# A change to a kernel

A Trainium2 kernel in raw Bass. Each change is traced through the code before it is run; then its result is given, and at the end why.

## The inputs

From the reference program:

~~~python
kernel_name = 'mk_adaln_ffn_d1_seqx_r8_3cc887'
~~~

The reference program's inputs, by name, type and shape:

~~~text
x: float32 [4, 256, 128]
cond_64: float32 [4, 64]
mask_BxS_bf1: bool [4, 256]
L0_cond_g_norm: float32 [128]
L0_cond_Wq: float32 [128, 1024]
L0_cond_Wkv: float32 [128, 128]
L0_cond_q_scale: float32 [64]
L0_cond_k_scale: float32 [64]
L0_cond_null_attn_bias: float32 [16]
L0_cond_w0: float32 [1, 128]
L0_cond_b0: float32 [128]
L0_cond_g0: float32 [128]
L0_cond_w1: float32 [128, 128]
L0_cond_b1: float32 [128]
L0_cond_g1: float32 [128]
L0_cond_w2: float32 [128, 16]
L0_cond_b2: float32 [16]
L0_cond_Wout: float32 [1024, 128]
L0_cond_g_out: float32 [128]
L0_ffn_n1_w: float32 [128]
L0_ffn_n2_w: float32 [128]
L0_ffn_wq: float32 [128, 128]
L0_ffn_wk: float32 [128, 128]
L0_ffn_wv: float32 [128, 128]
L0_ffn_wo: float32 [128, 128]
L0_ffn_qn_w: float32 [8]
L0_ffn_kn_w: float32 [8]
L0_ffn_gate_w: float32 [4, 128]
L0_ffn_e0_up: float32 [256, 128]
L0_ffn_e0_down: float32 [128, 256]
L0_ffn_e1_w1: float32 [256, 128]
L0_ffn_e1_w2: float32 [256, 128]
L0_ffn_e1_down: float32 [128, 256]
L0_ffn_e2_l1: float32 [256, 128]
L0_ffn_e2_l2: float32 [256, 256]
L0_ffn_e2_l3: float32 [256, 256]
L0_ffn_e2_l4: float32 [128, 256]
L0_ffn_e3_down: float32 [128, 128]
L0_ffn_e3_up: float32 [256, 128]
L0_ffn_e3_out: float32 [128, 256]
~~~

## The kernel

This version passes the check below. Parts that the changes do not touch are left out, as marked.

~~~python
import math
from contextlib import ExitStack
import concourse.bass as bass
from concourse import mybir
F32 = mybir.dt.float32
BF16 = mybir.dt.bfloat16
U8 = mybir.dt.uint8
ALU = mybir.AluOpType
ACT = mybir.ActivationFunctionType
AX = mybir.AxisListType
P = 128
B, S, D = 4, 256, 128
T = S // P
H, DH = 16, 64
M = H // 2
HD = D // H
HID = 256
E = 4
OFF = 32
DN = D - OFF
KEYS = S + 1
EARLY, LATE = slice(P + 1, KEYS), slice(1, P + 1)
GT = 3 * P
TW = GT + S
EPS = 1.1920929e-07
FAR = 1e30
ROOM = 60.0
C_GN, C_N1, C_N2, C_QS, C_KS, C_NULL, C_QN, C_KN = range(8)
C_ALL = C_KN + 4
R_GO, R_W0, R_B0, R_G0, R_B1, R_G1 = (D * i for i in range(6))
# ... lines 31 to 37 stand in the diff
A_ALL = A_O + M * D
W_QKV = 0
W_O = W_QKV + 3 * D
W_G = W_O + DN
W_E0 = W_G + E
W_E11 = W_E0 + HID
W_E12 = W_E11 + HID
W_L1 = W_E12 + HID
W_L2 = W_L1 + HID
W_L3 = W_L2 + 2 * HID
W_D3 = W_L3 + 2 * HID
W_U3 = W_D3 + D
W_DN = W_U3 + HID
# ... lines 51 to 67 left out
    count, last, found = {"act": 0, "dve": 0}, {}, {}
    for unit, pair, reader in PAIRS:
        count[reader] += 1
        found[unit] = (pair, reader, count[reader], last.get(pair))
        last[pair] = (reader, count[reader])
    return found
PAIR = pair_reads()
def adaln_ffn(nc, x_d, cols_d, rows_d, small_d, mask_d, null_d, wa_d, wb_d, out_d):
    with ExitStack() as ctx:
        def sb(name, shape, dt=F32):
            return ctx.enter_context(nc.sbuf_tensor(name, shape, dt))
        def ps(name, shape):
            return ctx.enter_context(nc.psum_tensor(name, shape, F32))
        def sem(name):
# ... lines 82 to 87 stand in the diff
        small = sb("small", [H, 2])
        mask_u8 = sb("mask_u8", [P, B, 3], U8)
        mask = sb("mask", [P, B, 3])
        wa = sb("wa", [P, A_ALL])
        wb = sb("wb", [P, W_ALL])
        ident = sb("ident", [P, P])
        sum_rows = sb("sum_rows", [P, 4, 32])
        later = sb("later", [P, P])
        minus_half = sb("minus_half", [P, H])
        ln_eps = sb("ln_eps", [P, B * T])
        rms_eps = sb("rms_eps", [P, 4])
        zeros = sb("zeros", [P, S])
        shift1 = sb("shift1", [P, 4])
# ... lines 101 to 115 left out
        eb0 = sb("eb0", [P, 2, M, S])
        eb1 = sb("eb1", [P, 2, M, P])
        ebx = sb("ebx", [2, 2, M, 2])
# ... lines 119 to 136 left out
        qt = sb("qt", [P, B, M, S])
        spread = sb("spread", [P, M, S])
        kvt = sb("kvt", [P, B, 3, 2 * DH])
        vn = kvt[:, :, :, DH:2 * DH]
        probs = sb("probs", [P, 6, 1024])
        pb = [probs[:, i] for i in range(6)]
        px = sb("px", [P, 2, 2, P])
        px_heads = px[:].rearrange("p b q (r x) -> p b x r q", x=32)
        o_raw = sb("o_raw", [P, M, S])
        on = sb("on", [P, M, S])
        ob = [o_raw, on]
        qsq = [o_raw[:, 4 * i:4 * (i + 1)].rearrange("p m i -> p (m i)").rearrange("p (h d) -> p h d", h=H) for i in range(2)]
        qn = [spread[:, 4 * i:4 * (i + 1)].rearrange("p m i -> p (m i)") for i in range(2)] + [pb[4], pb[5]]
        xb = on[:, 0:B, :]
        xk = probs[:, 0:2, :].rearrange("p a c -> p (a c)")[:, 0:B * KEYS].rearrange("p (b j) -> p b j", b=B)
# ... lines 152 to 157 stand in the diff
        x2 = sb("x2", [P, B * T, D])
        sq_x = scratch[:]
        sum_sq = sb("sum_sq", [P, 4])
        ve_rms = sb("ve_rms", [P, 4])
        rs_rms = sb("rs_rms", [P, 4])
        hT2 = sb("hT2", [P, S])
        s64 = sb("s64", [P, T, 2 * H])
        v64 = sb("v64", [P, T, 2 * H])
        l64 = sb("l64", [P, T, 2 * H])
        r64 = sb("r64", [P, T, 2 * H])
        n64 = sb("n64", [P, 2, T, 2 * H])
        i64 = sb("i64", [P, T, 2 * H])
# ... lines 170 to 196 left out
        h3b = on[:, 3:5, :]
        th1 = on[:, 5:7, :]
        si1 = spread[:, 0:2, :]
        banks = ps("banks", [P, 4096])
        sc = banks[:, 0:2048]
        oa = banks[:, 2048:3072]
        tm = banks[:, 3072:4096]
        zb = tm[:, 0:512]
        mb = tm[:, 512:1024]
        names = """ld_x ld_cols ld_rows ld_small ld_mask ld_wa ld_wb
            ld_null xc_late consts zeroed cleared warm_ready mask_ready shifts pos_ready
            bias_dve bias_pool bias_var bias_rstd bias_tanh_in bias_tanh bias_turn_in bias_turned bias_hT bias_mm1 bias_mm2
# ... lines 209 to 215 stand in the diff
            masks_ready ops_turned pair_act pair_dve qk2_chunk pv2_done o2_evac o2_turned rz2_ready ao_turned
            aoT_ready wo_done x3_done
                        f_stat f_var f_rstd f_ready f_turned xfT_ready gate_done lg_ready gate_w xs_ready gates
            gate_exp res_part u_done u_act silu_a h1_ready down_done stored""".split()
        s = {n: sem(n) for n in names}
        block = ctx.enter_context(nc.Block())
        def spread_from(dram, b, e):
            src = dram[b, e]
            return bass.AP(tensor=src.tensor, offset=src.offset, ap=[[0, DH], [1, M * S]])
        def tiles(a, b):
            return a[:, bass.ds(T * b, T)]
        def quarter(a, h):
# ... lines 228 to 238 left out
        def _(sp):
            sp.dma_start(x[:], x_d.rearrange("(n p) d -> p n d", p=P)).then_inc(s["ld_x"], 16)
            sp.dma_start(rows[:], bass.AP(tensor=rows_d.tensor, offset=0, ap=[[0, P], [1, R_ALL]])).then_inc(s["ld_rows"], 16)
            sp.dma_start(cols[:], cols_d).then_inc(s["ld_cols"], 16)
            sp.dma_start(small[:], small_d).then_inc(s["ld_small"], 16)
            sp.dma_start(wa[:], wa_d).then_inc(s["ld_wa"], 16)
            sp.dma_start(mask_u8[:], mask_d).then_inc(s["ld_mask"], 16)
            sp.dma_start(kvt[P - 1:P, :, 0], bass.AP(tensor=null_d.tensor, offset=0, ap=[[2 * DH, 1], [0, B], [1, 2 * DH]])).then_inc(s["ld_null"], 16)
            sp.dma_start(wb[:], wb_d).then_inc(s["ld_wb"], 16)
            sp.wait_ge(s["table_ready"], 1)
            sp.dma_start(table_d, table[:]).then_inc(s["table_stored"], 16)
            sp.wait_ge(s["table_stored"], 16)
            for g in range(2):
                for e in range(2):
                    src = bass.AP(tensor=table_d.tensor, offset=(8 * g + e) * TW + 1, ap=[[1, P], [2 * TW, 4], [1, S]])
                    sp.dma_start(eb0[:, e, 4 * g:4 * g + 4], src).then_inc(s[f"windows_loaded_{g}"], 16)
            src = bass.AP(tensor=table_d.tensor, offset=P, ap=[[TW, 1], [TW, 2], [2 * TW, M], [1, P]])
            sp.dma_start(eb1[P - 1:P], src).then_inc(s["bias_loaded"], 16)
            for e in range(2):
                for k in range(2):
                    src = bass.AP(tensor=table_d.tensor, offset=e * TW + P - 1, ap=[[2 * TW, 1], [2 * TW, M], [1, 1]])
                    sp.dma_start(ebx[k:k + 1, e, :, 1 - k:2 - k], src, allow_slow_non_contiguous=True).then_inc(s["bias_loaded"], 16)
            for g in range(2):
# ... lines 262 to 268 stand in the diff
                sp.wait_ge(s["zinv_stored"], 64 * (b + 1))
                if b:
                    sp.wait_ge(s["on_ready"], b)
                for e in range(2):
                    sp.dma_start(spread[DH * e:DH * (e + 1)].rearrange("p m i -> p (m i)"), spread_from(zinv_d, b, e)).then_inc(s["zinv_spread"], 16)
            with sp.Fori(0, B) as b:
                sp.wait_ge(s["res_part"], T * E * (b + 1))
                sp.dma_start(out_d.rearrange("(b n p) d -> p b n d", p=P, n=T)[:, b], tiles(x, b)).then_inc(s["stored"], 16)
            sp.wait_ge(s["stored"], 16 * B)
        @block.gpsimd
        def _(pool):
            n = [0]
            def step(ins):
# ... lines 282 to 291 left out
            step(pool.memset(xk[:, :, S:KEYS], 0.0))
# ... lines 293 to 300 left out
            def rstd(var, eps, ve_, out, ready, done, count, base):
                pool.wait_ge(ready, base + 1)
                pool.tensor_tensor(ve_, var, eps[:, 0:var.shape[1]], ALU.add).then_inc(count, 1)
# ... lines 304 to 313 left out
            def keys_input(h):
                pool.wait_ge(s["xb_ready"], h + 1)
                pool.tensor_copy(xk[:, T * h:T * (h + 1), 0:S], xb[:, T * h:T * (h + 1), S - 1::-1]).then_inc(s["xk_ready"], 1)
# ... lines 317 to 321 left out
            def newton(i, ss, r, steps, out, done):
# ... lines 323 to 325 left out
                root_step(pool.tensor_scalar(steps[0], steps[1], -0.5, 1.5, ALU.mult, ALU.add))
# ... lines 327 to 340 left out
            for t in range(1, 4):
                query_newton(t)
            newton(3, kss[:].rearrange("p b t -> p (b t)"), kroot[1][:], (kroot[2][:], kroot[3][:]), kin[:].rearrange("p b t -> p (b t)"), s["kinv_ready"])
            query_newton(4)
            pool.wait_ge(s["kv_read"], 5)
            pool.wait_ge(s["qinv_ready"], 5)
            for e in range(2):
                r = slice(DH * e, DH * (e + 1))
                pool.tensor_copy(kx[r, :, e], kT[r, :, 0:P + 1:P]).then_inc(s["kx_ready"], 1)
            pool.wait_ge(s["kx_ready"], 2)
            query_newton(5)
            later_windows(0)
            query_newton(6)
# ... lines 354 to 361 stand in the diff
            def rstd_of_y(b):
                rstd(mv[:, :, 1], ln_eps, ve[:], rs[:], s["y_stat"], s["y_rstd"], s["y_var"], b)
            def rstd_of_x2(b):
                rstd(sum_sq[:, 0:T], rms_eps, ve_rms[:, 0:T], rs_rms[:, 0:T], s["r_stat"], s["r_rstd"], s["r_var"], b)
            def values_cleared(buf, n):
                pool.memset(buf, 0.0).then_inc(s["v2_zeroed"], 1)
                pool.wait_ge(s["v2_zeroed"], n)
                return pool.memset(buf.rearrange("p b t h d -> p (b t h) d")[:, :, HD:HD + 1], 1.0)
            pool.tensor_copy(ident_bf[:], ident[:])
            pool.tensor_copy(later_bf[:], later[:])
            values_cleared(v2_late[:], 1).then_inc(s["masks_ready"], 1)
            pool.wait_ge(s["qk_chunk"], 6)
            values_cleared(v2_early, 2).then_inc(s["v2_cleared"], 1)
# ... lines 375 to 386 left out
            for h in range(2):
                rstd(sum_sq[:], rms_eps, ve_rms[:], rs_rms[:], s["f_stat"], s["f_rstd"], s["f_var"], h)
                pool.wait_ge(s["x3_done"], 2 * (h + 1))
                pool.tensor_tensor(quarter(x, h), quarter(x, h), quarter(x2, h), ALU.add).then_inc(s["xs_ready"], 1)
# ... lines 391 to 394 left out
        def _(act):
            nc_ = nc.scalar
            def bias_tanh(layer):
                act.wait_ge(s["bias_tanh_in"], layer + 1)
                nc_.activation(ht, hb, ACT.Tanh, scale=0.5).then_inc(s["bias_tanh"], 1)
            def bias_table():
                act.wait_ge(s["bias_top"], 1)
                act.wait_ge(s["cleared"], 1)
                nc_.activation(table[:, P - 1:P - 1 + S], mb[0:H, S:2 * S], ACT.Exp, bias=top[:, 3:4])
                nc_.activation(null_row, zeros[0:H, :], ACT.Exp, bias=top[:, 0:1]).then_inc(s["table_ready"], 1)
            def centred(h):
                act.wait_ge(s["shift_x_ready"], h + 1)
                for t in range(4 * h, 2 + 6 * h):
                    nc_.activation(xc[:, t], x[:, t], ACT.Identity, bias=shift_x[:, t:t + 1], scale=rs_x[:, t:t + 1]).then_inc(s["xc_ready"], 1)
            def keys_values_out(h):
                act.wait_ge(s["kv_proj"], h + 1)
                nc_.copy(kvt[0:P - 1, T * h:T * (h + 1), 0], halves(zb[0:P - 1], T)[:, :, 0:P])
                nc_.copy(kvt[:, T * h:T * (h + 1), 1], halves(zb, T)[:, :, P:S]).then_inc(s["kv_read"], 1)
            def extra_keys_values_out():
                act.wait_ge(s["kv_proj"], 4)
                act.wait_ge(s["cleared"], 1)
                nc_.copy(kvt[0:2, :, 2], zb[0:2].rearrange("p (b c) -> p b c", b=B)).then_inc(s["kv_read"], 1)
            def keys_out(h):
# ... lines 418 to 423 stand in the diff
                nc_.activation(ksq, kvt[:].rearrange("p b t c -> p (b t) c")[:, :, 0:DH], ACT.Square).then_inc(s["ksq_ready"], 1)
            def root(i, ss, ready, count, log, out):
                act.wait_ge(s[ready], count)
                nc_.activation(log, ss, ACT.Ln).then_inc(s["root_ln"], 1)
                act.wait_ge(s["root_ln"], i + 1)
                nc_.activation(out, log, ACT.Exp, scale=-0.5).then_inc(s["root_exp"], 1)
            def query_root(t):
                root(t - (t < 4), qss[:, t], "qss_ready", t + 1, qroot[0][:, t], qroot[1][:, t])
            def query_squares(t):
                act.wait_ge(s["q_proj"], t + 1)
                if t > 1:
                    act.wait_ge(s["qss_raw"], t - 1)
                nc_.activation(qsq[t % 2], slot(t).rearrange("p (h d) -> p h d", h=H), ACT.Square).then_inc(s["qsq_ready"], 1)
            def queries_out(t):
                act.wait_ge(s["q_turned"], t + 1)
                b, i = divmod(t, T)
                nc_.copy(qt[:, b, :, P * i:P * (i + 1)], halves(tm, M)).then_inc(s["qt_ready"], 1)
            nc_.preload_act_table(ACT.Tanh)
# ... lines 442 to 446 left out
            keys_values_out(0)
            bias_tanh(1)
            nc_.preload_act_table_set("natural_log_exp_and_others")
            query_root(1)
            query_squares(2)
            keys_values_out(1)
            bias_table()
            query_squares(3)
            query_root(2)
            keys_out(0)
            extra_keys_values_out()
            key_norms()
# ... lines 459 to 464 stand in the diff
            queries_out(0)
            query_squares(6)
            query_root(5)
            queries_out(1)
            query_squares(7)
            query_root(6)
            queries_out(2)
            query_root(7)
            queries_out(3)
            act.wait_ge(s["kinv_ready"], 1)
            def qkv_read(b):
                act.wait_ge(s["qkv_done"], b + 1)
# ... lines 477 to 479 left out
                nc_.copy(v2[b][:, :, :, 0:HD], group[:, :, 2 * D:3 * D].rearrange("p t (h d) -> p t h d", d=HD))
                if b > 1:
                    act.wait_ge(s["qkn_ready"], b - 1)
                nc_.copy(qk_raw[:, b % 2], group[:, :, 0:2 * D])
                if b:
                    act.wait_ge(s["s64_ready"], b)
                nc_.activation(sq2, group[:, :, 0:2 * D], ACT.Square).then_inc(s["pair_act"], 1)
            def head_roots(b):
                act.wait_ge(s["s64_ready"], b + 1)
                nc_.activation(l64[:], v64[:], ACT.Ln).then_inc(s["ln_done"], 1)
                act.wait_ge(s["ln_done"], b + 1)
                if b:
                    act.wait_ge(s["qkn_ready"], b)
                nc_.activation(r64[:], l64[:], ACT.Exp, scale=-0.5).then_inc(s["r64_ready"], 1)
            def weights(b, c):
                act.wait_ge(s["qk_chunk"], 6 * b + c + 1)
                if b:
                    act.wait_ge(s["z_done"], 2 * b - 1 + c // 3)
                k = c % 3 // 2
                nc_.activation(pb[c], sc[:, 1024 * (c % 2):1024 * (c % 2 + 1)], ACT.Exp,
                               bias=key_shift[:, b, k:k + 1], scale=kin[:, b, k:k + 1]).then_inc(s["exp_done"], 1)
            def extra_weights(b):
# ... lines 502 to 507 stand in the diff
                act.wait_ge(s["pv_done"], 2 * b + g + 1)
                if b > 1:
                    act.wait_ge(s["y_done"], b - 1)
                nc_.copy(ob[b % 2][:, 4 * g:4 * g + 4], halves(oa, 4)).then_inc(s["o_evac"], 1)
            for c in range(4):
                weights(0, c)
                queries_out(4 + c)
            extra_weights(0)
            for b in range(B):
                if b:
                    weights(b, 2)
                if b == 3:
# ... lines 520 to 532 left out
            def chunk2(b, n, i):
# ... lines 534 to 536 left out
                nc_.activation(pb[2 * (0, 2, 1)[n] + i], pair_of(("s", b, n, i)), ACT.Exp, bias=shift2[:, 3:4]).then_inc(s["pair_act"], 1)
            def evacuate2(b):
# ... lines 539 to 541 left out
                nc_.copy(o2s, zb).then_inc(s["o2_evac"], 1)
            def turned(b):
                act.wait_ge(s["ao_turned"], b + 1)
                nc_.copy(aoT[:], mb[:, 0:S]).then_inc(s["aoT_ready"], 1)
# ... lines 546 to 561 left out
            def unit(b, n, out, func=ACT.Gelu, scale=1.0, width=512):
                act.wait_ge(s["u_done"], 8 * b + n + 1)
                src = sc[:, 512 * (n % 4):512 * (n % 4) + width]
                nc_.activation(out, src if width < 512 else halves(src, 2), func, scale=scale).then_inc(s["u_act"], 1)
# ... lines 566 to 575 left out
            nc_.preload_act_table(ACT.Gelu)
# ... lines 577 to 585 left out
        def _(dve):
# ... lines 587 to 601 left out
            def bias_norm(layer, gain):
# ... lines 603 to 606 left out
                v.tensor_tensor(hb, hb, row(gain)[:, None, :].to_broadcast([P, T, D]), ALU.mult).then_inc(s["bias_tanh_in"], 1)
            def bias_silu(layer):
                dve.wait_ge(s["bias_tanh"], layer + 1)
                v.scalar_tensor_tensor(hb, ht, 1.0, hb, ALU.add, ALU.mult).then_inc(s["bias_turn_in"], 1)
# ... lines 611 to 617 left out
            def key_sums():
                dve.wait_ge(s["ksq_ready"], 1)
                part = kss[:].rearrange("p b t -> p (b t)")
                v.tensor_reduce(part[:, :, None], ksq, AX.X, ALU.add).then_inc(s["kss_raw"], 1)
                dve.wait_ge(s["kss_raw"], 1)
                v.tensor_scalar(part, part, 1e-24, None, ALU.max).then_inc(s["kss_ready"], 1)
            def query_sums(t):
                dve.wait_ge(s["qsq_ready"], t + 1)
                v.tensor_reduce(qss[:, t, :, None], qsq[t % 2], AX.X, ALU.add).then_inc(s["qss_raw"], 1)
                dve.wait_ge(s["qss_raw"], t + 1)
                v.tensor_scalar(qss[:, t], qss[:, t], 1e-24, None, ALU.max).then_inc(s["qss_ready"], 1)
            def queries_scaled(t):
# ... lines 630 to 632 left out
                v.tensor_tensor(qn[t % 4].rearrange("p (h d) -> p h d", h=H), slot(t).rearrange("p (h d) -> p h d", h=H),
                                qin[:, t, :, None].to_broadcast([P, H, DH]), ALU.mult).then_inc(s["qn_ready"], 1)
# ... lines 635 to 642 left out
            def x_shifts(h):
                dve.wait_ge(s["x_rstd"], h + 1)
                q = slice(4 * h, 4 * (h + 1))
# ... lines 646 to 648 left out
            def bias_first():
                dve.wait_ge(s["ld_rows"], 16)
                dve.wait_ge(s["pos_ready"], 1)
                for t in range(T):
                    last = v.scalar_tensor_tensor(hb[:, t], row(R_W0), pos[:, t:t + 1], row(R_B0), ALU.mult, ALU.add)
                step(last)
                bias_stats()
            def bias_second():
                dve.wait_ge(s["bias_mm1"], 1)
                step(v.tensor_tensor(hb, halves(mb[:, S:2 * S], T), row(R_B1)[:, None, :].to_broadcast([P, T, D]), ALU.add))
# ... lines 659 to 667 left out
            def shifts():
                dve.wait_ge(s["ld_mask"], 16)
                v.tensor_copy(mask[:], mask_u8[:]).then_inc(s["mask_ready"], 1)
                for sh, (rq, rk, width), bound in ((shift1, (R_QS, R_KS, DH), 8.0), (shift2, (R_QN, R_KN, HD), HD ** 0.5)):
# ... lines 672 to 675 left out
                    v.tensor_scalar(sh[:, 3:4], sh[:, 2:3], -bound, ROOM, ALU.mult, ALU.add)
                v.scalar_tensor_tensor(gain2[:], cols[:, C_QN:C_QN + 1].to_broadcast([P, 4]), HD ** -0.5, cols[:, C_KN:C_KN + 4], ALU.mult, ALU.mult)
                dve.wait_ge(s["mask_ready"], 1)
                v.tensor_scalar(key_shift[:], mask[:], -1.0, FAR, ALU.add, ALU.mult)
                step(v.scalar_tensor_tensor(qk_scale[:], cols[:, C_QS:C_QS + 1], 8.0, cols[:, C_KS:C_KS + 1], ALU.mult, ALU.mult))
                v.tensor_scalar(key_shift[:], key_shift[:], shift1[:, 3:4], None, ALU.add)
                v.tensor_scalar(kT[:, :, S:KEYS], cols[:, C_NULL:C_NULL + 1][:, None, :].to_broadcast([P, B, 1]), qk_scale[:, 0:1], None,
# ... lines 683 to 723 left out
            def square_sums(first, n, stat):
                part = x2[:, first:first + n]
                v.tensor_tensor(sq_x[:, 0:n], part, part, ALU.mult).then_inc(s["sq_x_ready"], 1)
                n_sq[0] += 1
                dve.wait_ge(s["sq_x_ready"], n_sq[0])
                v.tensor_reduce(sum_sq[:, 0:n, None], sq_x[:, 0:n], AX.X, ALU.add).then_inc(stat, 1)
            def over_rms(first, n, ready):
                v.tensor_tensor(xc[:, first:first + n], x2[:, first:first + n], rs_rms[:, 0:n, None].to_broadcast([P, n, D]),
# ... lines 732 to 741 left out
            def head_sums(b):
                dve.wait_ge(s["pair_act"], PAIR["p", b][2])
                v.tensor_reduce(s64[:], sq2.rearrange("p t (h d) -> p t h d", d=HD), AX.X, ALU.add).then_inc(s["s64_raw"], 1)
                dve.wait_ge(s["s64_raw"], b + 1)
                v.tensor_scalar(v64[:], s64[:], 1.0 / HD, EPS, ALU.mult, ALU.add).then_inc(s["s64_ready"], 1)
            def head_norms(b):
# ... lines 748 to 752 left out
                v.scalar_tensor_tensor(i64[:], n64[:, 1], 1.5, r64[:], ALU.add, ALU.mult).then_inc(s["newton"], 1)
# ... lines 754 to 756 left out
                for w in range(2):
                    last = v.tensor_tensor(qkn[:, w].rearrange("p t (h d) -> p t h d", d=HD), qk_raw[:, b % 2, :, D * w:D * (w + 1)].rearrange("p t (h d) -> p t h d", d=HD),
                                           i64[:, :, H * w:H * (w + 1), None].to_broadcast([P, T, H, HD]), ALU.mult)
                last.then_inc(s["qkn_ready"], 1)
            def operands_out(b):
                dve.wait_ge(s["ops_turned"], b + 1)
                turned, dst = pair_of(("t", b)), operands[b % 2]
                v.tensor_copy(dst[:, 0:S], turned[:, 0:S])
                v.tensor_tensor(halves(dst[:, S:5 * S], 4), turned[:, None, S:2 * S].to_broadcast([P, 4, S]),
                                gain2[:, :, None].to_broadcast([P, 4, S]), ALU.mult).then_inc(s["pair_dve"], 1)
            def weigh(b, c):
                g, k = divmod(c, 3)
                dve.wait_ge(s["exp_done"], 6 * b + c + 1)
# ... lines 770 to 773 left out
                v.tensor_tensor(p, p, w, ALU.mult).then_inc(s["mult_done"], 1)
            def weigh_extra(b):
                dve.wait_ge(s["px_exp"], b + 1)
                part = px_heads[0:2, b % 2, 0:4]
                v.tensor_tensor(part, part, ebx[:].rearrange("k e (g r) q -> k (e g) r q", g=2), ALU.mult).then_inc(s["px_ready"], 1)
            def inverse_sums(b):
                dve.wait_ge(s["z_done"], 2 * b + 2)
                v.tensor_scalar(zmx[:], zb[:, 0:S], 1e-37, None, ALU.max).then_inc(s["zmax_done"], 1)
# ... lines 782 to 795 left out
            def scaled_y(b):
# ... lines 797 to 801 left out
                v.tensor_tensor(tiles(x2, b), yn[:], row(R_GO)[:, None, :].to_broadcast([P, T, D]), ALU.mult).then_inc(s["x2_done"], 1)
# ... lines 803 to 842 left out
            def weighted_outputs(b):
# ... lines 844 to 847 left out
                v.tensor_tensor(ao[:].rearrange("p t (h d) -> p t h d", h=H), view[:, :, :, 0:HD],
                                rz2[:].to_broadcast([P, T, H, HD]), ALU.mult).then_inc(s["pair_dve"], 1)
            def add_attention(b):
                dve.wait_ge(s["wo_done"], b + 1)
                v.tensor_tensor(tiles(x2, b)[:, :, OFF:D], tiles(x2, b)[:, :, OFF:D],
                                halves(mb[:, 0:T * DN], T), ALU.add).then_inc(s["x3_done"], 1)
# ... lines 854 to 873 left out
            def gate_exponents(h):
# ... lines 875 to 880 left out
                gate(v.tensor_tensor(num, clean, quarter(g1[0], h)[:, :, None].to_broadcast([P, NT, E]), ALU.subtract))
            def gate_weights(h):
# ... lines 883 to 886 left out
                gate(v.tensor_reduce(more, prob, AX.X, ALU.add))
                gate(v.reciprocal(inverse, more))
                gate(v.tensor_tensor(sel, prob, inverse[:, :, None].to_broadcast([P, NT, E]), ALU.mult))
                mine = sel[:, :, :, None].to_broadcast([P, NT, E, E])
                other = sel[:, :, None, :].to_broadcast([P, NT, E, E])
                before = tri[:, None, :, :].to_broadcast([P, NT, E, E])
# ... lines 893 to 895 left out
                gate(v.tensor_tensor(equal, greater, ties, ALU.add))
                gate(v.tensor_reduce(num, equal, AX.X, ALU.add))
                gate(v.scalar_tensor_tensor(clean, num, 2.0, sel, ALU.is_lt, ALU.mult))
                gate(v.tensor_reduce(total, clean, AX.X, ALU.add))
                gate(v.tensor_scalar(more, total, 1e-8, None, ALU.add))
                gate(v.reciprocal(inverse, more))
                gate(v.tensor_tensor(wts, clean, inverse[:, :, None].to_broadcast([P, NT, E]), ALU.mult))
                gate(v.tensor_scalar(wts[:, :, 1:2], wts[:, :, 1:2], 0.5, None, ALU.mult))
            wts = ga[4]
            def silu_expert(b):
                dve.wait_ge(s["u_act"], 7 * b + 5)
                v.scalar_tensor_tensor(si1, th1, 1.0, halves(sc[:, 0:512], 2), ALU.add, ALU.mult).then_inc(s["silu_a"], 1)
# ... lines 908 to 911 left out
            def add_experts(b):
                for t in range(T):
                    dve.wait_ge(s["down_done"], 2 * b + t + 1)
                    for i in range(E):
                        dst = x[:, T * b + t, OFF:D]
                        last = v.scalar_tensor_tensor(dst, oa[:, 512 * t + DN * i:512 * t + DN * (i + 1)],
                                                      wts[:, T * b + t, i:i + 1], dst, ALU.mult, ALU.add)
                        last.then_inc(s["res_part"], 1)
                        dve.wait_ge(s["res_part"], T * E * b + E * t + i + 1)
            def add_singly(b):
                for n in range(T * E):
                    t, j = divmod(n, E)
                    i = (0, 1, 3, 2)[j]
                    dst = x[:, T * b + t, OFF:D]
                    dve.wait_ge(s["down_done"], T * 2 + T * E * (b - 2) + n + 1)
                    v.scalar_tensor_tensor(dst, product_bank(n), wts[:, T * b + t, i:i + 1], dst, ALU.mult, ALU.add).then_inc(s["res_part"], 1)
# ... lines 928 to 978 left out
        def _(pe):
            mm, turn = nc.tensor.matmul, nc.tensor.transpose
# ... lines 981 to 984 left out
                last.then_inc(s["bias_turned"], 1)
            def keys_values(h):
                pe.wait_ge(s["xk_ready"], h + 1)
                if h:
                    pe.wait_ge(s["kv_read"], 1)
                for b in range(T * h, T * (h + 1)):
                    out = zb[:, S * (b % 2):S * (b % 2 + 1)]
                    mm(out[:, 0:P], xk[:, b, EARLY], wa[:, A_KV:A_KV + 2 * DH], start=True, stop=True)
                    last = mm(out[:, P:S], xk[:, b, LATE], wa[:, A_KV:A_KV + 2 * DH], start=True, stop=True)
                last.then_inc(s["kv_proj"], 1)
            def extra_keys_values():
                pe.wait_ge(s["kv_read"], 2)
# ... lines 997 to 1002 stand in the diff
                else:
                    pe.wait_ge(s["table_ready"], 1)
                mm(halves(mb, T), wa[:, A_KK:A_KK + 2 * DH], xk[:, T * h:T * (h + 1), 0:S], start=True, stop=True).then_inc(s["kv_proj"], 1)
            def query_half(t, k):
                b, i = divmod(t, T)
                if t > 2:
                    pe.wait_ge(s["qn_ready"], t - 2)
                else:
                    pe.wait_ge(s["xb_ready"], 1 + t // 2)
                last = mm(slot(t)[:, 512 * k:512 * (k + 1)], xb[:, b, P * i:P * (i + 1)], wa[:, A_Q + 512 * k:A_Q + 512 * (k + 1)], start=True, stop=True)
                if k:
                    last.then_inc(s["q_proj"], 1)
            def queries(t):
                query_half(t, 0)
                query_half(t, 1)
            def warm_up(n):
                for _ in range(n):
                    mm(mb[:, 0:S], warm[:, 0:P], warm[:], start=True, stop=True)
            def turn_queries(t):
                pe.wait_ge(s["qn_ready"], t + 1)
                if t:
# ... lines 1024 to 1029 stand in the diff
            def turn_x(h):
                pe.wait_ge(s["xc_ready"], 2 + 4 * h)
                pe.wait_ge(s["xc_late"], 2)
                for t in range(4 * h, 4 * h + 4):
                    last = turn(sc[:, D * t:D * (t + 1)], xc[:, t], ident[:])
                last.then_inc(s["xt_done"], 1)
            pe.wait_ge(s["warm_ready"], 1)
            warm_up(10)
            pe.wait_ge(s["consts"], 1)
            turn_x(0)
            warm_up(2)
            pe.wait_ge(s["ld_wa"], 16)
            query_half(0, 0)
# ... lines 1043 to 1045 left out
            for t in range(T):
                last = mm(mb[:, S + D * t:S + D * (t + 1)], hT[:, P * t:P * (t + 1)], wa[:, A_W1:A_W1 + D], start=True, stop=True)
            last.then_inc(s["bias_mm1"], 1)
            queries(1)
            keys_values(0)
            turn_x(1)
            bias_turn(1)
            queries(2)
            pe.wait_ge(s["bias_hT"], 2)
            mm(mb[0:H, S:2 * S], wa[:, A_W2:A_W2 + H], hT[:], start=True, stop=True).then_inc(s["bias_mm2"], 1)
            keys_values(1)
            queries(3)
            keys(0)
# ... lines 1059 to 1064 stand in the diff
            turn_queries(1)
            queries(7)
            turn_queries(2)
            turn_queries(3)
            def scores(b, c):
                g, k = divmod(c, 3)
                if 6 * b + c < 2:
                    pe.wait_ge(s["qn_ready"], 2 * B - 2 + c)
                else:
                    pe.wait_ge(s["exp_done"], 6 * b + c - 1)
                for e in range(2):
                    r = slice(DH * e, DH * (e + 1))
                    if k < 2:
# ... lines 1078 to 1080 left out
                        lhs, rhs = kT[r, b, LATE], qt[r, b, 4 * g:4 * g + 4, P:S]
                    out = sc[:, 1024 * (c % 2) + 512 * e:1024 * (c % 2) + 512 * (e + 1)]
                    last = mm(out.rearrange("p (m i) -> p m i", m=rhs.shape[1]), lhs, rhs, start=True, stop=True)
                last.then_inc(s["qk_chunk"], 1)
            def extra_scores(b):
                if b > 2:
                    pe.wait_ge(s["y_norm"], b - 2)
                elif b == 0:
                    pe.wait_ge(s["qt_ready"], 2 * B)
                    pe.wait_ge(s["kx_ready"], 2)
                for e in range(2):
                    last = mm(mb[0:2, 16 * e:16 * (e + 1)].rearrange("p (m q) -> p m q", q=2), kx[:, b, e],
                              qt[:, b, :, P - 1:S:P], start=True, stop=True)
# ... lines 1094 to 1115 stand in the diff
                    pe.wait_ge(s["zmax_done"], b)
                elif g == 0:
                    pe.wait_ge(s["qt_ready"], 2 * B)
                late = pb[3 * g + 2].rearrange("p (e m i) -> p e m i", e=2, m=4)
                for e in range(2):
                    for part in range(2):
                        for r in range(4):
                            out = zb[32 * r:32 * (r + 1), 0:S]
                            if part == 0:
                                rhs = pb[3 * g + r // 2][:, 512 * e + S * (r % 2):512 * e + S * (r % 2 + 1)]
                            else:
# ... lines 1127 to 1132 stand in the diff
            def out_product(b):
                pe.wait_ge(s["on_ready"], b + 1)
                for t in range(T):
                    for m in range(M):
                        last = mm(mb[:, S + D * t:S + D * (t + 1)], ob[b % 2][:, m, P * t:P * (t + 1)],
                                  wa[:, A_O + D * m:A_O + D * (m + 1)], start=(m == 0), stop=(m == M - 1))
                last.then_inc(s["y_done"], 1)
            def pair_free(unit):
                before = PAIR[unit][3]
                if before:
                    pe.wait_ge(s["pair_" + before[0]], before[1])
            def turn_x2(b):
                pe.wait_ge(s["h2_ready"], b + 1)
                if b == 0:
                    pe.wait_ge(s["px_exp"], B)
                elif b == 3:
# ... lines 1149 to 1153 left out
            def project2(b):
# ... lines 1155 to 1157 left out
                if b < 2:
                    pe.wait_ge(s["o_evac"], 2 * (b + 3))
                for t in range(T):
                    last = mm(pair_of(("p", b))[:, 512 * t:512 * t + 3 * D], hT2[:, P * t:P * (t + 1)], wb[:, W_QKV:W_QKV + 3 * D], start=True, stop=True)
                last.then_inc(s["qkv_done"], 1)
            def turn_operands(b):
                pe.wait_ge(s["qkn_ready"], b + 1)
                pair_free(("t", b))
                if b == 0:
                    pe.wait_ge(s["exp_done"], 6 * B - 1)
# ... lines 1168 to 1177 left out
            for b in range(B - 1):
# ... lines 1179 to 1186 left out
                if b == 2:
                    pe.wait_ge(s["px_exp"], b + 1)
# ... lines 1189 to 1195 left out
            def round2(b, n):
                if n == 0:
                    pe.wait_ge(s["pair_dve"], PAIR["t", b][2])
                if b == 0 and n == 0:
                    pe.wait_ge(s["exp_done"], 6 * B)
# ... lines 1201 to 1207 left out
                for i, j in enumerate(heads):
                    for r in range(4):
                        rows_ = slice(32 * r, 32 * (r + 1))
                        mm(bank[r][:, wide * i:wide * (i + 1)], k[rows_, j, first:first + P], q[rows_, first:S],
                           start=(i == 0), stop=False, skip_group_check=True)
                for r in range(4):
                    last = mm(halves(bank[r], len(heads))[:, :, 0:P], ident_bf[:], later_bf[:, None, :].to_broadcast([P, len(heads), P]),
# ... lines 1215 to 1217 left out
            def values2(b, g):
# ... lines 1219 to 1221 left out
                elif g == 0:
                    pe.wait_ge(s["zmax_done"], B)
                for k in range(2):
                    for part in range(2):
                        weights = v2[b][:, part].rearrange("p h d -> p (h d)")
                        for r in range(4):
                            out = zb[32 * r:32 * (r + 1), S * g:S * (g + 1)]
                            if part == 0:
# ... lines 1230 to 1234 left out
                            last = mm(out, weights[:, first:first + 32], rhs, start=(g == 0 and k == 0 and part == 0),
                                      stop=(g == 1 and k == 1 and part == 1), skip_group_check=True)
# ... lines 1237 to 1256 left out
            def out_product2(b):
                pe.wait_ge(s["aoT_ready"], b + 1)
                for t in range(T):
                    last = mm(mb[:, DN * t:DN * (t + 1)], aoT[:, P * t:P * (t + 1)], wb[:, W_O:W_O + DN], start=True, stop=True)
# ... lines 1261 to 1267 left out
            def gate_product(h):
                pe.wait_ge(s["xfT_ready"], h + 1)
                for t in range(4):
                    last = mm(pair_of(("g", h))[:, 512 + E * t:512 + E * (t + 1)], xfT[:, 2 * h + t // 2, P * (t % 2):P * (t % 2 + 1)],
# ... lines 1272 to 1331 left out
            def layer(n, w, src, outs=2):
                chunks = len(src)
                for o in range(outs):
                    for i, part in enumerate(src):
                        last = mm(sc[:, 512 * (n % 4) + S * o:512 * (n % 4) + S * (o + 1)],
                                  wb[:, w + HID * i + P * o:w + HID * i + P * (o + 1)], part, start=(i == 0), stop=(i == chunks - 1))
# ... lines 1338 to 1357 left out
            def down_singly(b):
                pe.wait_ge(s["h1_ready"], b + 1)
                pe.wait_ge(s["u_act"], 7 * b + 6)
                for n in range(T * E):
# ... lines 1362 to 1366 left out
                    for k in range(2):
                        w = W_DN + (2 * i + k) * DN
                        last = mm(product_bank(n), h[:, k, P * t:P * (t + 1)], wb[:, w:w + DN], start=(k == 0), stop=(k == 1))
                    last.then_inc(s["down_done"], 1)
            def down(b):
# ... lines 1372 to 1374 left out
                for t in range(T):
                    for i, h in ((0, h0), (1, h1), (3, h3b), (2, h2c)):
                        if t == 0 and i == 2:
                            pe.wait_ge(s["u_act"], 7 * b + 7)
                        for k in range(2):
                            w = W_DN + (2 * i + k) * DN
                            last = mm(oa[:, 512 * t + DN * i:512 * t + DN * (i + 1)], h[:, k, P * t:P * (t + 1)], wb[:, w:w + DN],
# ... lines 1382 to 1412 left out
def kernel(**a):
    import numpy as np
    from concourse import bacc
    from concourse.bass_utils import run_bass_kernel_spmd
    a = {k: np.asarray(v) for k, v in a.items()}
    c = {k[len("L0_cond_"):]: v for k, v in a.items() if k.startswith("L0_cond_")}
    f = {k[len("L0_ffn_"):]: v for k, v in a.items() if k.startswith("L0_ffn_")}
    cond = a["cond_64"]
    def chunks(w):
        return np.concatenate([w[i:i + P] for i in range(0, w.shape[0], P)], axis=1)
    by_four = np.arange(P) // HD % 4
    order = np.array([HD * (4 * r + 2 * g + k) + d for g in range(2) for r in range(4) for k in range(2) for d in range(HD)])
    cols = np.stack([c["g_norm"], f["n1_w"], f["n2_w"], np.tile(c["q_scale"], 2), np.tile(c["k_scale"], 2),
                     np.tile(cond[0], 2), np.tile(f["qn_w"], H)] +
# ... lines 1427 to 1433 stand in the diff
                         f["e3_up"].T] + downs, axis=1)
    assert wa.shape[1] == A_ALL and wb.shape[1] == W_ALL and rows.shape[1] == R_ALL
    told = a["mask_BxS_bf1"]
    mask = np.zeros((P, B, 3), told.dtype)
    mask[P - 1, :, 0] = True
    mask[:P - 1, :, 0] = told[:, P - 2::-1].T
    mask[:, :, 1] = told[:, S - 2:P - 2:-1].T
    mask[:2, :, 2] = told[:, S - 1::-P].T
    arrays = {"x": a["x"].reshape(B * S, D), "cols": cols, "rows": rows, "small": np.stack([c["b2"], c["null_attn_bias"]], axis=1),
              "mask": mask, "null": np.concatenate([cond[0], cond[1]])[None], "wa": wa, "wb": wb}
    arrays = {f"in_{k}": np.ascontiguousarray(v) for k, v in arrays.items()}
    nc = bacc.Bacc("TRN2", target_bir_lowering=False, num_devices=1)
    ins = [nc.dram_tensor(k, v.shape, mybir.dt.from_np(v.dtype), kind="ExternalInput").ap() for k, v in arrays.items()]
    out = nc.dram_tensor("out", (B * S, D), F32, kind="ExternalOutput").ap()
# ... lines 1448 to 1450 left out
~~~

## The check

Each version is built for the chip and then run in the instruction-level simulator with its race detector on. The run must end, and the outputs must be finite and agree with the reference within bounds. A version can fail by a data race, a semaphore race, a deadlock, NaN or inf, wrong values, a read of memory that it has not written, or a refusal by the build. The simulator fills memory that was never written with NaN and refuses most reads of bytes that still belong to an earlier tile.

## Change 1, to the kernel above

~~~diff
--- before.py
+++ after.py
@@ -31,7 +31,7 @@
 R_QS, R_KS = (6 * D + DH * i for i in range(2))
 R_QN, R_KN = 6 * D + 2 * DH, 6 * D + 2 * DH + HD
 R_ALL = R_KN + HD
-A_KK, A_KV, A_W1 = 0, DH, 3 * DH
+A_KK, A_KV, A_VV, A_W1 = 0, DH, 2 * DH, 4 * DH
 A_W2 = A_W1 + P
 A_Q = A_W2 + H
 A_O = A_Q + H * DH
@@ -82,6 +82,7 @@
             return ctx.enter_context(nc.semaphore(name))
         table_d = nc.dram_tensor("bias_table", (H, TW), F32, kind="Internal").ap()
         zinv_d = nc.dram_tensor("softmax_inverse_sums", (B, 2, 2, 4, S), F32, kind="Internal").ap()
+        own_d = nc.dram_tensor("own_key_weights", (B, 2, 2, M), F32, kind="Internal").ap()
         x = sb("x", [P, B * T, D])
         cols = sb("cols", [P, C_ALL])
         rows = sb("rows", [P, R_ALL])
@@ -152,6 +153,9 @@
         ksq = on[:, 4:7, :].rearrange("p m i -> p (m i)").rearrange("p (n d) -> p n d", n=3 * B)
         kroot = [sb(f"kroot{i}", [P, 3 * B]) for i in range(4)]
         qroot = [sb(f"qroot{i}", [P, B * T, H]) for i in range(4)]
+        own = sb("own", [P, B, 2, M])
+        own_v = sb("own_v", [P, B, 2])
+        own_part = sb("own_part", [P, 2, M])
         zmx = sb("zmx", [P, S])
         zin = sb("zin", [P, S])
         yn = sb("yn", [P, T, D])
@@ -209,7 +213,7 @@
             bias_top table_ready table_stored windows_loaded_0 windows_loaded_1 windows_copied bias_loaded
             x_parts x_stat x_var x_rstd shift_x_ready xc_ready xt_done xb_ready xk_ready kv_proj kv_read ksq_ready kss_raw kss_ready kinv_ready
             kx_ready root_ln root_exp root_steps q_proj qsq_ready qss_raw qss_ready qinv_ready qn_ready q_turned qt_ready
-            qk_chunk qk_x exp_done px_exp px_ready mult_done pv_done z_done o_evac
+            qk_chunk qk_x exp_done px_exp px_ready own_stored own_loaded own_v_done own_v_ready own_weighed own_added mult_done pv_done z_done o_evac
             zmax_done zinv_ready zinv_stored zinv_spread on_ready y_done y_parts y_stat y_var y_rstd y_norm x2_done
             r_stat r_var r_rstd h2_ready h2_turned hT2_ready qkv_done raw_ready ln_done s64_ready r64_ready qkn_ready
             v2_zeroed v2_cleared sq_x_ready s64_raw newton
@@ -262,7 +266,21 @@
                 sp.wait_ge(s[f"windows_loaded_{g}"], 32)
             src = bass.AP(tensor=table_d.tensor, offset=GT, ap=[[TW, 1], [TW, 2], [2 * TW, M], [1, S]])
             sp.dma_start(eb0[P - 1:P], src).then_inc(s["bias_loaded"], 16)
+            def own_weights(b):
+                sp.wait_ge(s["px_ready"], b + 1)
+                for q in range(2):
+                    rows_ = px_heads[1 - q:2 - q, b % 2, 0:4, :, q].rearrange("k (e g) r -> k e g r", e=2)
+                    dst = own_d[b].rearrange("e q (g r) -> q e g r", g=2)[q:q + 1]
+                    sp.dma_start(dst, rows_, allow_slow_non_contiguous=True).then_inc(s["own_stored"], 16)
+                sp.wait_ge(s["own_stored"], 32 * (b + 1))
+                for e in range(2):
+                    src = own_d[b, e]
+                    sp.dma_start(own[DH * e:DH * (e + 1), b].rearrange("p q m -> p (q m)"),
+                                 bass.AP(tensor=src.tensor, offset=src.offset, ap=[[0, DH], [1, 2 * M]])).then_inc(s["own_loaded"], 16)
+            own_weights(0)
             for b in range(B):
+                if b < B - 1:
+                    own_weights(b + 1)
                 sp.wait_ge(s["zinv_ready"], b + 1)
                 for r in range(4):
                     sp.dma_start(zinv_d[b, :, :, r].rearrange("e g s -> (e g) s"), zin[32 * r:32 * r + 4, :]).then_inc(s["zinv_stored"], 16)
@@ -354,8 +372,15 @@
             later_windows(1)
             query_newton(7)
             def normalised(b):
+                pool.wait_ge(s["own_loaded"], 32 * (b + 1))
+                pool.wait_ge(s["own_v_ready"], 1)
+                pool.tensor_tensor(own_part[:], own[:, b], own_v[:, b, :, None].to_broadcast([P, 2, M]), ALU.mult).then_inc(s["own_weighed"], 1)
+                pool.wait_ge(s["own_weighed"], b + 1)
+                pool.wait_ge(s["o_evac"], 2 * (b + 1))
+                columns = ob[b % 2][:, :, P - 1:S:P].rearrange("p m q -> p q m")
+                pool.tensor_tensor(columns, columns, own_part[:], ALU.add).then_inc(s["own_added"], 1)
+                pool.wait_ge(s["own_added"], b + 1)
                 pool.wait_ge(s["zinv_spread"], 32 * (b + 1))
-                pool.wait_ge(s["o_evac"], 2 * (b + 1))
                 for m in range(M):
                     last = pool.tensor_tensor(ob[b % 2][:, m], ob[b % 2][:, m], spread[:, m], ALU.mult)
                 last.then_inc(s["on_ready"], 1)
@@ -418,6 +443,9 @@
                 act.wait_ge(s["kv_proj"], 3 + 2 * h)
                 act.wait_ge(s["shifts"], 1)
                 nc_.activation(kT[:, T * h:T * (h + 1), 0:S], halves(mb, T), ACT.Copy, scale=qk_scale[:, 0:1]).then_inc(s["kv_read"], 1)
+            def own_values_out():
+                act.wait_ge(s["own_v_done"], 1)
+                nc_.copy(own_v[:].rearrange("p b q -> p (b q)"), zb[:, 0:2 * B]).then_inc(s["own_v_ready"], 1)
             def key_norms():
                 act.wait_ge(s["kv_read"], 4)
                 act.wait_ge(s["ld_null"], 16)
@@ -459,6 +487,7 @@
             query_squares(4)
             query_root(3)
             keys_out(1)
+            own_values_out()
             root(3, kss[:].rearrange("p b t -> p (b t)"), "kss_ready", 1, kroot[0][:], kroot[1][:])
             query_squares(5)
             query_root(4)
@@ -502,6 +531,7 @@
                 act.wait_ge(s["qk_x"], b + 1)
                 if b > 1:
                     act.wait_ge(s["z_done"], 2 * b - 2)
+                    act.wait_ge(s["own_stored"], 32 * (b - 1))
                 nc_.activation(px_heads[0:2, b % 2, 0:4], mb[0:2, 0:32].rearrange("p (x r q) -> p x r q", x=4, q=2), ACT.Exp,
                                bias=key_shift[0:2, b, 2:3], scale=kin[0:2, b, 2:3]).then_inc(s["px_exp"], 1)
             def evacuate(b, g):
@@ -997,6 +1027,9 @@
                 for b in range(B):
                     last = mm(zb[0:2, P * b:P * (b + 1)], xk[:, b, 0:P + 1:P], wa[:, A_KV:A_KV + 2 * DH], start=True, stop=True)
                 last.then_inc(s["kv_proj"], 1)
+            def own_values():
+                pe.wait_ge(s["kv_read"], 4)
+                mm(zb[:, 0:2 * B].rearrange("p (b q) -> p b q", q=2), wa[:, A_VV:A_VV + 2 * DH], xk[:, :, P::-P], start=True, stop=True).then_inc(s["own_v_done"], 1)
             def keys(h):
                 if h:
                     pe.wait_ge(s["kv_read"], 3)
@@ -1024,6 +1057,7 @@
                     pe.wait_ge(s["qt_ready"], t)
                 else:
                     pe.wait_ge(s["kv_read"], 5)
+                    pe.wait_ge(s["own_v_ready"], 1)
                 for m in range(M):
                     last = turn(tm[:, P * m:P * (m + 1)], qn[t % 4][:, P * m:P * (m + 1)], ident[:])
                 last.then_inc(s["q_turned"], 1)
@@ -1059,6 +1093,7 @@
             extra_keys_values()
             queries(4)
             keys(1)
+            own_values()
             queries(5)
             turn_queries(0)
             queries(6)
@@ -1094,22 +1129,19 @@
                 last.then_inc(s["qk_x"], 1)
             def values(b, g):
                 pe.wait_ge(s["mult_done"], 6 * b + 3 * g + 3)
-                pe.wait_ge(s["px_ready"], b + 1)
                 if b or g:
                     pe.wait_ge(s["o_evac"], 2 * b + g)
                 late = pb[3 * g + 2].rearrange("p (e m i) -> p e m i", e=2, m=4)
                 for k in range(2):
-                    for part in range(3):
+                    for part in range(2):
                         for e in range(2):
                             out = oa[DH * e:DH * (e + 1), 512 * k:512 * (k + 1)]
                             by_pair = out.rearrange("p (m i) -> p m i", m=2)
                             if part == 0:
                                 rhs = pb[3 * g + k][:, 512 * e:512 * (e + 1)]
-                            elif part == 1:
+                            else:
                                 out, rhs = by_pair[:, :, P:S], late[:, e, 2 * k:2 * k + 2]
-                            else:
-                                out, rhs = by_pair[:, :, P - 1:S:P], px_heads[:, b % 2, 2 * e + g, 2 * k:2 * k + 2]
-                            last = mm(out, vn[:, b, part], rhs, start=(part == 0), stop=(part == 2))
+                            last = mm(out, vn[:, b, part], rhs, start=(part == 0), stop=(part == 1))
                 last.then_inc(s["pv_done"], 1)
             def sums(b, g):
                 if g == 0 and b:
@@ -1127,6 +1159,7 @@
                                 out, rhs = out[:, P:S], late[:, e, r]
                             last = mm(out, sum_rows[:, 2 * e + g], rhs, start=(g == 0 and e == 0 and part == 0), stop=False, skip_group_check=True)
                 if g == 1:
+                    pe.wait_ge(s["px_ready"], b + 1)
                     for q in range(2):
                         last = mm(zb[:, P * (q + 1) - 1:P * (q + 1)], px[:, b % 2, q], sum_rows[:, 0, 0:1], start=False, stop=True, skip_group_check=True)
                 last.then_inc(s["z_done"], 1)
@@ -1427,7 +1460,7 @@
                     [np.where(by_four == j, np.tile(f["kn_w"], H), 0).astype(f["kn_w"].dtype) for j in range(4)], axis=1)
     rows = np.concatenate([c["g_out"], c["w0"][0], c["b0"], c["g0"], c["b1"], c["g1"], c["q_scale"], c["k_scale"],
                            f["qn_w"], f["kn_w"]])[None]
-    wa = np.concatenate([c["Wkv"][:, :DH], c["Wkv"], c["w1"], c["w2"], c["Wq"], chunks(c["Wout"])], axis=1)
+    wa = np.concatenate([c["Wkv"][:, :DH], c["Wkv"], c["Wkv"][:, DH:], c["w1"], c["w2"], c["Wq"], chunks(c["Wout"])], axis=1)
     downs = [chunks(f[n][OFF:].T) for n in ("e0_down", "e1_down", "e2_l4", "e3_out")]
     wb = np.concatenate([f["wq"].T, f["wk"].T, f["wv"].T[:, order], f["wo"][OFF:].T[order], f["gate_w"].T, f["e0_up"].T, f["e1_w1"].T,
                          f["e1_w2"].T, f["e2_l1"].T, chunks(f["e2_l2"].T), chunks(f["e2_l3"].T), f["e3_down"].T,
~~~

### Trace

1. The hunks, in order.
- `A_VV` is added and `A_W1` goes to `4 * DH`; every later `wa` offset moves by 64 columns.
- `own_d`: DRAM (B, 2, 2, M).
- SBUF `own` [P,B,2,M], `own_v` [P,B,2], `own_part` [P,2,M].
- Six semaphores: own_stored, own_loaded, own_v_done, own_v_ready, own_weighed, own_added.
- SP: `own_weights(b)` stores two slices of `px` and reloads them broadcast. It is called for 0, then for b+1 at the top of iteration b.
- Pool: `normalised` adds the own-key product to columns 127 and 255 of `ob`.
- ACT: `own_values_out`, and an own_stored wait in `extra_weights`.
- PE: `own_values` into `zb`; a wait in `turn_queries(0)`; `values` loses part 2 and its px_ready wait; `sums` gains that wait.
- Host: `wa` gets a second value block.

2. Weight columns. The host order is K (64), K+V (128), V (64), w1. `A_KV = 64`, so K+V covers 64 to 191; `A_VV = 128` gives V at 128 to 191 followed by V at 192 to 255; `A_W1 = 256`. The stationary slice of 128 columns is V twice, so both halves of `zb` carry value dims. The width assert grows by 64 on both sides. This closes.

3. Which token does each column mean? `xk` is reversed, so index 128 is position 127 and index 0 is position 255. `P::-P` gives 128 then 0, hence q=0 is position 127 and q=1 is position 255. `kvt[0:2,:,2]` used `0:P+1:P`, so px row 0 is position 255 and row 1 is position 127. The store takes row `1 - q`, the only one that `ebx` fills (`1 - k`). Heads: x is `2*e+g`, m is `4*g+r`, and the destination `e q (g r)` matches. Values agree.

4. Are `own_values` operands alive? PE waits kv_read 4. ACT raises kv_read in order: values 0, values 1, keys 0, extra, keys 1; so 4 means `zb` has been read by the extra copy. `xk` lies in `probs[:, 0:2]`; the first printed overwrites are `weights` on ACT, which follow `own_values_out` on that engine, and that copy waits for own_v_done. `turn_queries(0)` rewrites `tm`, which includes `zb`, after own_v_ready 1. Closed by that added line.

5. PSUM and engines. Pool reads `own_v`, `own` and `ob`, all SBUF; ACT does the PSUM read. In `values`, part 0 starts each 512-column bank and part 1 adds into P:S with stop. Columns 127 and 255 get their own-key term later from Pool, after `o_evac >= 2 * (b + 1)` and before the multiplication by `spread`; `own_added` separates the two Pool operations. The scaling still covers the sum.

6. Does `px` survive its DMA read? For b=2, `extra_weights` waits `own_stored >= 32`, both stores of b=0; for b=3, 64. SP issues the stores of b+1 only after `sp.wait_ge(s["own_stored"], 32 * (b + 1))`, so those values cannot be mixed between rounds. The PE read of px is kept by z_done 2b-2, and `sums` now waits `px_ready` before its px matmul. Both readers are covered.

7. Can SP block? Iteration 0 needs px_ready 2 before it stores the inverse sums of b=0. `extra_scores(1)` has no y_norm wait, and `extra_weights(1)` has no z_done wait of its own. `weights(1, c)` needs z_done 1 or 2, which come from `sums(0, ...)`. In iteration 2, px_ready 4 needs y_norm 1, from b=0, whose spread was issued in iteration 0. No printed line closes a cycle; the call order on PE and DVE is partly left out.

8. own_loaded, by numbers. Its increments are two DMAs of 16 for each b, and its wait is `pool.wait_ge(s["own_loaded"], 32 * (b + 1))`. SP runs `own_weights(0)`: own_stored reaches 32, then loads L0 and L1 into `own[0:64, 0]` and `own[64:128, 0]` are issued. SP has no wait on own_loaded anywhere in the printed code. It enters iteration 0 and at once runs `own_weights(1)`: px_ready 2, two stores, own_stored 64, then loads L2 and L3, on the same semaphore. Is anything between L1 and L2 dependent on L0 and L1 having landed?

9. The candidates: px_ready 2 comes from DVE after px_exp 2, which comes from ACT and PE. The only reader of own_loaded is Pool in `normalised`. What Pool publishes after that wait is own_weighed and own_added, which Pool alone waits for, then on_ready. On_ready 1 needs zinv_spread 32, and SP issues those DMAs only after `own_weights(1)` has returned. If px_ready 2 depended on on_ready 1, the program would deadlock; so in any program that runs, L2 and L3 are issued without knowledge of L0 and L1.

10. Does the SP queue order them? The Trainium skill's DMA page says completion is not FIFO per issuing engine, and that two DMAs in flight sharing one semaphore let a wait pass before the earlier one has fully landed, since early increments of the later one fill the count. With 16 engines finishing apart, 32 can be made of part of L0 and L1 plus part of L2 and L3. The own_stored wait of 64 covers the stores alone, not L0 and L1. The skill's page asks for one semaphore per slot in flight, which own_loaded is not.

11. Middle and last trip. At iteration 1, `if b: sp.wait_ge(s["on_ready"], b)` puts on_ready 1 before that iteration's spread, but `own_weights(2)` runs earlier in the iteration, with zinv_stored 64 from iteration 0 behind it. Nothing there waits for the loads of b=1 either. `own_weights(3)` follows on_ready 1 only, so loads of b=2 are still unordered against those of b=3. By contrast, zinv_spread is ordered: its next issue waits on_ready b, which follows Pool's wait for it.

12. Does the data race rank first? Pool's read of `own[:, 0]` rests on the mixed count, so the same flaw touches data; the direct fault is a wait that different increments can meet. In practice L0 and L1 probably land long before, so values would likely be right. SBUF growth is under 1 KiB per partition, and no total can be formed from the printed lines.

13. Weighing. Layout, lifetimes and operands hold in every place printed. The unordered increments of own_loaded are structural and hold on every schedule. The expected first failure is a semaphore race on own_loaded, ahead of a less likely hang in the left-out call order.

Verdict before the run: it fails with a semaphore race (chance of passing: 12 in 100).

### Result

The version was refused by the build.

~~~text
ValueError: Unable to balance aps with more than 3 dims for APs own_key_weights and px with shapes [2, 8, 1, 1] and [1, 4, 4, 1]; aps [[16, 2], [1, 8], [1, 1], [1, 1]] and [[512, 1], [1, 4], [32, 4], [1, 1]]
  line 1481, in kernel: adaln_ffn(nc, *ins, out)
  line 242, in adaln_ffn: @block.sync
  line 280, in _: own_weights(0)
  line 274, in own_weights: sp.dma_start(dst, rows_, allow_slow_non_contiguous=True).then_inc(s["own_stored"], 16)
~~~

## Trying a fix

The build cannot balance a store in `own_weights`. The px side, [1, 4, 4, 1], walks `(e g)` with step 1 and `r` with step 32, plus a one-element tail. The own_key_weights side joins `(g r)` into 8 under an `e` step of 16, giving [2, 8, 1, 1]. The px side alone has four dims, 1, 4, 4 and 1, against a limit of three. The added `rearrange` of `dst` set it off. A repair needs simpler walks: one store per query and head column moves four elements and resembles the ebx load that passes. Eight stores make 128 per round, so both own_stored waits change. Steps 8 to 11 also hold: loads of successive rounds share own_loaded in flight; a wait on SP after each pair orders the next increments after those counted.

~~~diff
--- before.py
+++ after.py
@@ -270,12 +270,15 @@
                 sp.wait_ge(s["px_ready"], b + 1)
                 for q in range(2):
-                    rows_ = px_heads[1 - q:2 - q, b % 2, 0:4, :, q].rearrange("k (e g) r -> k e g r", e=2)
-                    dst = own_d[b].rearrange("e q (g r) -> q e g r", g=2)[q:q + 1]
-                    sp.dma_start(dst, rows_, allow_slow_non_contiguous=True).then_inc(s["own_stored"], 16)
-                sp.wait_ge(s["own_stored"], 32 * (b + 1))
+                    for e in range(2):
+                        for g in range(2):
+                            rows_ = px_heads[1 - q:2 - q, b % 2, 2 * e + g, :, q]
+                            dst = own_d[b, e, q:q + 1, 4 * g:4 * (g + 1)]
+                            sp.dma_start(dst, rows_, allow_slow_non_contiguous=True).then_inc(s["own_stored"], 16)
+                sp.wait_ge(s["own_stored"], 128 * (b + 1))
                 for e in range(2):
                     src = own_d[b, e]
                     sp.dma_start(own[DH * e:DH * (e + 1), b].rearrange("p q m -> p (q m)"),
                                  bass.AP(tensor=src.tensor, offset=src.offset, ap=[[0, DH], [1, 2 * M]])).then_inc(s["own_loaded"], 16)
+                sp.wait_ge(s["own_loaded"], 32 * (b + 1))
             own_weights(0)
             for b in range(B):
@@ -532,5 +535,5 @@
                 if b > 1:
                     act.wait_ge(s["z_done"], 2 * b - 2)
-                    act.wait_ge(s["own_stored"], 32 * (b - 1))
+                    act.wait_ge(s["own_stored"], 128 * (b - 1))
                 nc_.activation(px_heads[0:2, b % 2, 0:4], mb[0:2, 0:32].rearrange("p (x r q) -> p x r q", x=4, q=2), ACT.Exp,
                                bias=key_shift[0:2, b, 2:3], scale=kin[0:2, b, 2:3]).then_inc(s["px_exp"], 1)
~~~

Each store now has one partition, four strided elements and a four-element contiguous target, so balancing stays within three dims. Both own_stored waits use 128 per round, and each own_loaded increment is ordered after the earlier pair. The new SP wait depends only on DMAs already issued, so it closes no cycle. Remaining risks are the negative-step matmul operand, SBUF space, and the order in left-out lines once guarded by the px_ready wait in `values`. Chance of passing: 68 in 100.

The patched version passed the check.

The run confirms that the four-element stores build and that the patched version passes, though it was not run on a chip. The patch cures the build fault. The `rearrange` of `dst` did not set that fault off, as the text before the patch says: it only puts `q` before `e`, and the steps of 16 for `e` and 1 for `(g r)` come from the layout of `own_d`. The store does not fit because `px` alone walks four dims: its one partition, `(e g)`, `r` and the one-element tail. The own_loaded wait on SP was not tested alone, so the run does not prove it was needed. It follows the counting rule, but SP now stands until each pair of loads lands. The stores per round grow from two to eight; their number is the price.

## Why change 1 failed

The message gives the limit of 3 dims; that it applies to the px side, whose one partition, `(e g)`, `r` and one-element tail make four, is inferred from the printed shapes. The order of `e`, `g` and `r` may be right as a mapping and still split too finely. Before the change no DMA touched `px`: `values` and `sums` read it on the chip through matmul operands, so nothing had to be balanced.

On a chip. The build refuses this version, so no program exists and nothing reaches a chip.

The trace in hindsight. Step 3 was right as far as it went: it checked that "the destination `e q (g r)` matches" as a mapping of heads, and no step wrote out the strides of the two DMA sides. Step 13's "Layout, lifetimes and operands hold in every place printed" was thus false for the layout of this store. The shape of `px` and the split `(r x)` with x=32 make the four dims visible before a run. The flag `allow_slow_non_contiguous=True` marked a transfer with single-element runs.

Steps 8 to 11 hold on the shared increments of `own_loaded`: those of the next batch were ordered neither after Pool's wait nor after the increments it counts. The checker never judged this, because the build stopped earlier; step 13's expected first failure, a semaphore race, was therefore wrong. In the patched version SP waits for `32 * (b + 1)` before it issues the next batch, which supplies the second of these orders.

To carry over. When a change adds a DMA between two rearranged views, write the strides and counts of both sides, split their innermost runs to a common length, keep the partition dim and a unit dim for a strided innermost run, and compare the count of each side with the builder's limit of 3 before tracing semaphores.
